# Spreading the attention-times-values product of each tile group over four points in the following group's schedule

A Trainium2 kernel in raw Bass, reviewed for correctness before it was run.

## The reference

~~~python
import numpy as np
import jax
import jax.numpy as jnp
def _softmax(x, axis=-1):
    return jax.nn.softmax(x, axis=axis)
def _gelu(x):
    return jax.nn.gelu(x, approximate=True)
def _silu(x):
    return jax.nn.silu(x)
def _sigmoid(x):
    return jax.nn.sigmoid(x)
def _layernorm(x, axis=-1, eps=1e-05):
    m = jnp.mean(x, axis=axis, keepdims=True)
    v = jnp.var(x, axis=axis, keepdims=True)
    return (x - m) / jnp.sqrt(v + eps)
def _scatter_add(tgt, idx, src, axis=0):
    return tgt.at[idx].add(src)
def _segment_sum(src, seg, n):
    return jax.ops.segment_sum(src, seg, n)
kernel_name = 'mk_adj_resnorm_d4_adj_r2_ac0af1'
def setup_inputs(seed: int=0):
    np.random.seed(seed)
    _w = jnp.asarray
    def _rec_inputs():
        import jax
        import jax.numpy as jnp
        _gk = jax.random.key(seed)
        x = -0.0003929 + 0.9999 * jax.random.normal(jax.random.fold_in(_gk, 1), (16, 512, 256), jnp.float32)
        _a = jax.random.bernoulli(jax.random.fold_in(_gk, 2), 0.03125, (512, 512))
        _a = jnp.logical_or(_a, jnp.swapaxes(_a, -1, -2))
        _a = jnp.logical_or(_a, jnp.eye(512, dtype=bool))
        _af = _a.astype(jnp.float32)
        _af = _af * jax.random.uniform(jax.random.fold_in(_gk, 3), (512, 512), jnp.float32, 0.05, 1)
        adj = _af
        return (x, adj)
    x, adj = _rec_inputs()
    def _L0_gnn_setup():
        import jax, jax.numpy as jnp
        import numpy as np
        B, N, F_IN, F_OUT = (16, 1024, 256, 256)
        key = jax.random.key(seed)
        k1, k2, k3 = jax.random.split(key, 3)
        x = jax.random.normal(k1, (B, N, F_IN), dtype=jnp.float32)
        adj = jax.random.uniform(k2, (N, N), dtype=jnp.float32)
        bound = np.sqrt(6.0 / F_OUT)
        weight = jax.random.uniform(k3, (F_IN, F_OUT), dtype=jnp.float32, minval=-bound, maxval=bound)
        bias = jnp.zeros((F_OUT,), dtype=jnp.float32)
        return {'x': x, 'adj': adj, 'weight': weight, 'bias': bias}
    _L0_gnn_all = _L0_gnn_setup()
    _L0_gnn_in = {k: v for k, v in _L0_gnn_all.items() if k in ('weight', 'bias')}
    del _L0_gnn_all
    def _L1_gnn_setup():
        import jax, jax.numpy as jnp
        import numpy as np
        B, N, D, H = (16, 1025, 256, 8)
        LN_EPS = 1e-05
        def _make_mask(key, n):
            n_proto = n - 1
            adj = jax.random.bernoulli(key, 0.03, (n_proto, n_proto)).astype(jnp.float32)
            adj = jnp.clip(adj + adj.T + jnp.eye(n_proto, dtype=jnp.float32), 0.0, 1.0)
            mask = jnp.zeros((n, n), dtype=jnp.float32)
            mask = mask.at[0, :].set(1.0).at[:, 0].set(1.0)
            mask = mask.at[1:, 1:].set(adj)
            return mask
        key = jax.random.key(seed)
        ks = jax.random.split(key, 7)
        s = 1.0 / np.sqrt(D)
        return {'x': jax.random.normal(ks[0], (B, N, D), dtype=jnp.float32), 'w_qkv': jax.random.uniform(ks[1], (D, 3 * D), dtype=jnp.float32, minval=-s, maxval=s), 'w_proj': jax.random.uniform(ks[2], (D, D), dtype=jnp.float32, minval=-s, maxval=s), 'b_proj': jnp.zeros((D,), dtype=jnp.float32), 'ln_gamma': jnp.ones((D,), dtype=jnp.float32), 'ln_beta': jnp.zeros((D,), dtype=jnp.float32), 'attn_mask': _make_mask(ks[3], N)}
    _L1_gnn_all = _L1_gnn_setup()
    _L1_gnn_in = {k: v for k, v in _L1_gnn_all.items() if k in ('w_qkv', 'w_proj', 'b_proj', 'ln_gamma', 'ln_beta')}
    del _L1_gnn_all
    def _L2_gnn_setup():
        import jax, jax.numpy as jnp
        import numpy as np
        B, N, D, T = (64, 128, 256, 3)
        def _lin(v, W, b):
            return jnp.einsum('...i,oi->...o', v, W) + b
        key = jax.random.key(seed)
        ks = jax.random.split(key, 12)
        s2 = 1.0 / np.sqrt(2 * D)
        s1 = 1.0 / np.sqrt(D)
        return {'x': jax.random.normal(ks[0], (B, N, D), jnp.float32), 'in_mat': jax.random.uniform(ks[1], (N, N), jnp.float32) / N, 'out_mat': jax.random.uniform(ks[2], (N, N), jnp.float32) / N, 'w3_w': jax.random.normal(ks[3], (D, 2 * D), jnp.float32) * s2, 'w3_b': jnp.zeros((D,), jnp.float32), 'u3_w': jax.random.normal(ks[4], (D, D), jnp.float32) * s1, 'u3_b': jnp.zeros((D,), jnp.float32), 'w4_w': jax.random.normal(ks[5], (D, 2 * D), jnp.float32) * s2, 'w4_b': jnp.zeros((D,), jnp.float32), 'w5_w': jax.random.normal(ks[6], (D, 2 * D), jnp.float32) * s2, 'w5_b': jnp.zeros((D,), jnp.float32), 'u5_w': jax.random.normal(ks[7], (D, D), jnp.float32) * s1, 'u5_b': jnp.zeros((D,), jnp.float32)}
    _L2_gnn_all = _L2_gnn_setup()
    _L2_gnn_in = {k: v for k, v in _L2_gnn_all.items() if k in ('w3_w', 'w3_b', 'u3_w', 'u3_b', 'w4_w', 'w4_b', 'w5_w', 'w5_b', 'u5_w', 'u5_b')}
    del _L2_gnn_all
    def _L3_gnn_setup():
        import jax, jax.numpy as jnp
        import numpy as np
        B, N, D, H = (4, 1024, 256, 8)
        HD = D // H
        key = jax.random.key(seed)
        ks = jax.random.split(key, 10)
        x = jax.random.normal(ks[0], (B, N, D), dtype=jnp.float32)
        adj = (jax.random.uniform(ks[1], (N, N)) < 0.1).astype(jnp.float32)
        s = 1.0 / np.sqrt(D)
        Wq = jax.random.normal(ks[2], (D, D), dtype=jnp.float32) * s
        Wk = jax.random.normal(ks[3], (D, D), dtype=jnp.float32) * s
        Wv = jax.random.normal(ks[4], (D, D), dtype=jnp.float32) * s
        Wo = jax.random.normal(ks[5], (D, D), dtype=jnp.float32) * s
        bq = jnp.zeros((D,), jnp.float32)
        bk = jnp.zeros((D,), jnp.float32)
        bv = jnp.zeros((D,), jnp.float32)
        bo = jnp.zeros((D,), jnp.float32)
        return {'x': x, 'adj': adj, 'Wq': Wq, 'bq': bq, 'Wk': Wk, 'bk': bk, 'Wv': Wv, 'bv': bv, 'Wo': Wo, 'bo': bo}
    _L3_gnn_all = _L3_gnn_setup()
    _L3_gnn_in = {k: v for k, v in _L3_gnn_all.items() if k in ('Wq', 'bq', 'Wk', 'bk', 'Wv', 'bv', 'Wo', 'bo')}
    del _L3_gnn_all
    return {'x': x, 'adj': adj, 'L0_gnn_weight': _L0_gnn_in['weight'], 'L0_gnn_bias': _L0_gnn_in['bias'], 'L1_gnn_w_qkv': _L1_gnn_in['w_qkv'], 'L1_gnn_w_proj': _L1_gnn_in['w_proj'], 'L1_gnn_b_proj': _L1_gnn_in['b_proj'], 'L1_gnn_ln_gamma': _L1_gnn_in['ln_gamma'], 'L1_gnn_ln_beta': _L1_gnn_in['ln_beta'], 'L2_gnn_w3_w': _L2_gnn_in['w3_w'], 'L2_gnn_w3_b': _L2_gnn_in['w3_b'], 'L2_gnn_u3_w': _L2_gnn_in['u3_w'], 'L2_gnn_u3_b': _L2_gnn_in['u3_b'], 'L2_gnn_w4_w': _L2_gnn_in['w4_w'], 'L2_gnn_w4_b': _L2_gnn_in['w4_b'], 'L2_gnn_w5_w': _L2_gnn_in['w5_w'], 'L2_gnn_w5_b': _L2_gnn_in['w5_b'], 'L2_gnn_u5_w': _L2_gnn_in['u5_w'], 'L2_gnn_u5_b': _L2_gnn_in['u5_b'], 'L3_gnn_Wq': _L3_gnn_in['Wq'], 'L3_gnn_bq': _L3_gnn_in['bq'], 'L3_gnn_Wk': _L3_gnn_in['Wk'], 'L3_gnn_bk': _L3_gnn_in['bk'], 'L3_gnn_Wv': _L3_gnn_in['Wv'], 'L3_gnn_bv': _L3_gnn_in['bv'], 'L3_gnn_Wo': _L3_gnn_in['Wo'], 'L3_gnn_bo': _L3_gnn_in['bo']}
def reference(x, adj, L0_gnn_weight, L0_gnn_bias, L1_gnn_w_qkv, L1_gnn_w_proj, L1_gnn_b_proj, L1_gnn_ln_gamma, L1_gnn_ln_beta, L2_gnn_w3_w, L2_gnn_w3_b, L2_gnn_u3_w, L2_gnn_u3_b, L2_gnn_w4_w, L2_gnn_w4_b, L2_gnn_w5_w, L2_gnn_w5_b, L2_gnn_u5_w, L2_gnn_u5_b, L3_gnn_Wq, L3_gnn_bq, L3_gnn_Wk, L3_gnn_bk, L3_gnn_Wv, L3_gnn_bv, L3_gnn_Wo, L3_gnn_bo):
    import jax
    import jax.numpy as jnp
    def _L0_gnn_ref(x, adj, weight, bias):
        import jax, jax.numpy as jnp
        import numpy as np
        B, N, F_IN, F_OUT = (16, 1024, 256, 256)
        deg = adj.sum(axis=1)
        deg_inv_sqrt = jnp.where(deg > 0, jax.lax.rsqrt(deg), 0.0)
        norm_adj = adj * deg_inv_sqrt[:, None] * deg_inv_sqrt[None, :]
        support = jnp.einsum('bni,io->bno', x, weight)
        output = jnp.einsum('nm,bmo->bno', norm_adj, support)
        return output + bias
    def _L1_gnn_ref(x, w_qkv, w_proj, b_proj, ln_gamma, ln_beta, attn_mask):
        import jax, jax.numpy as jnp
        import numpy as np
        B, N, D, H = (16, 1025, 256, 8)
        LN_EPS = 1e-05
        def _make_mask(key, n):
            n_proto = n - 1
            adj = jax.random.bernoulli(key, 0.03, (n_proto, n_proto)).astype(jnp.float32)
            adj = jnp.clip(adj + adj.T + jnp.eye(n_proto, dtype=jnp.float32), 0.0, 1.0)
            mask = jnp.zeros((n, n), dtype=jnp.float32)
            mask = mask.at[0, :].set(1.0).at[:, 0].set(1.0)
            mask = mask.at[1:, 1:].set(adj)
            return mask
        b, n, d = x.shape
        hd = d // H
        scale = hd ** (-0.5)
        qkv = (x @ w_qkv).reshape(b, n, 3, H, hd).transpose(2, 0, 3, 1, 4)
        q, k, v = (qkv[0], qkv[1], qkv[2])
        attn = jnp.einsum('bhnd,bhmd->bhnm', q, k) * scale
        attn = jnp.where(attn_mask[None, None] == 0, -jnp.inf, attn)
        attn = jax.nn.softmax(attn, axis=-1)
        o = jnp.einsum('bhnm,bhmd->bhnd', attn, v).transpose(0, 2, 1, 3).reshape(b, n, d)
        o = o @ w_proj + b_proj
        mu = jnp.mean(o, axis=-1, keepdims=True)
        var = jnp.mean(jnp.square(o - mu), axis=-1, keepdims=True)
        ln = (o - mu) * jax.lax.rsqrt(var + LN_EPS) * ln_gamma + ln_beta
        return o + ln
    def _L2_gnn_ref(x, in_mat, out_mat, w3_w, w3_b, u3_w, u3_b, w4_w, w4_b, w5_w, w5_b, u5_w, u5_b):
        import jax, jax.numpy as jnp
        import numpy as np
        B, N, D, T = (64, 128, 256, 3)
        def _lin(v, W, b):
            return jnp.einsum('...i,oi->...o', v, W) + b
        h = x
        for _ in range(T):
            a_in = jnp.einsum('nm,bmd->bnd', in_mat, h)
            a_out = jnp.einsum('nm,bmd->bnd', out_mat, h)
            av = jnp.concatenate([a_in, a_out], axis=-1)
            z = jax.nn.sigmoid(_lin(av, w3_w, w3_b) + _lin(h, u3_w, u3_b))
            r = jax.nn.sigmoid(_lin(av, w4_w, w4_b) + _lin(h, u3_w, u3_b))
            hv = jnp.tanh(_lin(av, w5_w, w5_b) + _lin(r * h, u5_w, u5_b))
            h = (1.0 - z) * h + z * hv
        return h
    def _L3_gnn_ref(x, adj, Wq, bq, Wk, bk, Wv, bv, Wo, bo):
        import jax, jax.numpy as jnp
        import numpy as np
        B, N, D, H = (4, 1024, 256, 8)
        HD = D // H
        b, n, d = x.shape
        q = (x @ Wq + bq).reshape(b, n, H, HD)
        k = (x @ Wk + bk).reshape(b, n, H, HD)
        v = (x @ Wv + bv).reshape(b, n, H, HD)
        scores = jnp.einsum('bqhd,bkhd->bhqk', q, k) / jnp.sqrt(jnp.float32(HD))
        scores = scores + (1.0 - adj)[None, None, :, :] * -1000000000.0
        attn = jax.nn.softmax(scores, axis=-1)
        out = jnp.einsum('bhqk,bkhd->bqhd', attn, v).reshape(b, n, d)
        return out @ Wo + bo
    x = _layernorm(x + _L0_gnn_ref(x, adj, L0_gnn_weight, L0_gnn_bias), axis=-1)
    x = _layernorm(x + _L1_gnn_ref(x, L1_gnn_w_qkv, L1_gnn_w_proj, L1_gnn_b_proj, L1_gnn_ln_gamma, L1_gnn_ln_beta, adj), axis=-1)
    x = _layernorm(x + _L2_gnn_ref(x, adj, adj, L2_gnn_w3_w, L2_gnn_w3_b, L2_gnn_u3_w, L2_gnn_u3_b, L2_gnn_w4_w, L2_gnn_w4_b, L2_gnn_w5_w, L2_gnn_w5_b, L2_gnn_u5_w, L2_gnn_u5_b), axis=-1)
    x = _layernorm(x + _L3_gnn_ref(x, adj, L3_gnn_Wq, L3_gnn_bq, L3_gnn_Wk, L3_gnn_bk, L3_gnn_Wv, L3_gnn_bv, L3_gnn_Wo, L3_gnn_bo), axis=-1)
    return x
_drawn_inputs = setup_inputs
def setup_inputs(seed=0):
    import zlib
    import numpy as np
    out = dict(_drawn_inputs(seed))
    spreads = {'L0_gnn_bias': (0.0, 0.1),
     'L1_gnn_b_proj': (0.0, 0.1),
     'L1_gnn_ln_gamma': (1.0, 0.2),
     'L1_gnn_ln_beta': (0.0, 0.1),
     'L2_gnn_w3_b': (0.0, 0.38),
     'L2_gnn_u3_b': (0.0, 0.329),
     'L2_gnn_w4_b': (0.0, 2.0),
     'L2_gnn_w5_b': (0.0, 0.1),
     'L2_gnn_u5_b': (0.0, 0.1),
     'L3_gnn_bq': (0.0, 0.1),
     'L3_gnn_bk': (0.0, 0.1),
     'L3_gnn_bv': (0.0, 0.1),
     'L3_gnn_bo': (0.0, 0.1)}
    factors = {}
    for name, (base, spread) in spreads.items():
        noise = np.random.default_rng([zlib.crc32(name.encode()), seed]).standard_normal(out[name].shape)
        drawn = base * np.exp(spread * noise) if base else spread * noise
        out[name] = jnp.asarray(drawn.astype(out[name].dtype))
    for name, factor in factors.items():
        out[name] = (out[name] * factor).astype(out[name].dtype)
    return out
~~~

## The kernel before

This version passed the check below.

Parts that the change does not touch are left out, as marked.

~~~python
from contextlib import ExitStack
import concourse.bass as bass
from concourse import mybir
F32 = mybir.dt.float32
F32R = mybir.dt.float32r
BF16 = mybir.dt.bfloat16
ALU = mybir.AluOpType
ACT = mybir.ActivationFunctionType
AX_X = mybir.AxisListType.X
P = 128
BANKS = 8
STREAMS = 2
LN_EPS = 1e-5
MASKED = 3e38
FAR = 1e9
GRU_STEPS = 3
LEAD = 3
P_RING = 4
SPARE = 32
HI, LO = 0, 1
PLAN = [
    [(('scale', 0), 0), (('ax', 0), 0), (('scale', 1), 0), (('w0', 0), 0), (('ax', 1), 0), (('norm0', 0), 0),
     (('x1T', 0), 0), (('w0', 1), 0), (('qkv', 1, 0), 0)],
    [(None, 0), (('norm0', 1), 2), (('x1T', 1), 3), (('qkv', 1, 1), 2)],
    [(None, 4), (('proj1', 0), 2), (('norm_o', 0), 2), (('norm1', 0), 2), (('x2T', 0), 3),
     (('adj_h', 0, 0), 3), (('gates', 0, 0), 3), (('update', 0, 0), 2), (('blend', 0, 0, 0), 2),
     (('blend', 0, 1, 0), 3)],
    [(('hT', 0, 0), 0), (('proj1', 1), 0), (('adj_h', 1, 0), 0), (('norm_o', 1), 0), (('gates', 1, 0), 0),
     (('norm1', 1), 0), (('update', 1, 0), 0), (('blend', 1, 0, 0), 0), (('blend', 1, 1, 0), 0),
     (('x2T', 1), 0), (('adj_h', 0, 1), 0), (('hT', 1, 0), 0), (('gates', 0, 1), 0), (('blend', 0, 0, 1), 0),
     (('adj_h', 2, 0), 0), (('update', 0, 1), 0), (('blend', 0, 1, 1), 0), (('gates', 2, 0), 0),
     (('hT', 0, 1), 0), (('update', 2, 0), 0), (('adj_h', 1, 1), 0), (('blend', 2, 0, 0), 0),
     (('blend', 2, 1, 0), 0), (('gates', 1, 1), 0), (('hT', 2, 0), 0), (('update', 1, 1), 0),
     (('norm2', 0), 0), (('x3T', 0), 0), (('blend', 1, 0, 1), 0), (('blend', 1, 1, 1), 0), (('qkv', 3, 0), 0),
     (('hT', 1, 1), 0)],
    [(None, 1), (('adj_h', 2, 1), 2), (('gates', 2, 1), 2), (('update', 2, 1), 1), (('blend', 2, 0, 1), 2),
     (('blend', 2, 1, 1), 2), (('hT', 2, 1), 4), (('norm2', 1), 3), (('x3T', 1), 3), (('qkv', 3, 1), 0)],
    [(None, 4), (('proj3', 0), 3), (('norm3', 0), 0)],
]
class Signal:
    ROUND = 16
    def __init__(self, sem, steps):
        self.sem, self.steps, self.next = sem, list(steps), 0
        self.total = -(-len(self.steps) // self.ROUND) * self.ROUND
    def value(self, i):
        return self.total if i == len(self.steps) - 1 else i + 1
    def at(self, step, it):
        return it * self.total + self.value(self.steps.index(step))
    def raised_by(self, instruction, step):
        i = self.next
        assert self.steps[i] == step, (self.sem, self.steps[i], step)
        instruction.then_inc(self.sem, self.value(i) - (self.value(i - 1) if i else 0))
        self.next = (i + 1) % len(self.steps)
def attention_step(layer, t, tiles, per_group):
    step = [("attend", layer, "scores", t + LEAD)] if t + LEAD < tiles else []
    step.append(("attend", layer, "transpose", t))
    if t % per_group == 2 and t >= per_group:
        step.append(("attend", layer, "values", t // per_group - 1))
    if t == tiles - 1:
        step.append(("attend", layer, "values", t // per_group))
    return step
def weave(steps, chain):
    out, n = [], 0
    for unit, follow in chain:
        if unit:
            out.append(unit)
        for step in steps[n:n + follow]:
            out += step
        n += follow
    for step in steps[n:]:
        out += step
    return out
def adj_resnorm_kernel(nc, x, adj, w0, b0, wqkv, wproj, bproj, gamma, beta, w3, w3b, u3, u3b, w4, w4b,
                       w5, w5b, u5, u5b, wq, bq, wk, bk, wv, bv, wo, bo, out):
    B, N, D = x.shape
    H = 8
    HD = D // H
    NT = N // P
    FT = D // P
    HG = P // HD
    G = H // HG
    HALVES = 2
    QH = N // HALVES
    QT = QH // P
    PASSES = B // STREAMS
    SCALE = float(HD) ** -0.5
    GROUP = HG * QT
    GROUPS = G * HALVES
    TILES = GROUPS * GROUP
    ALL = STREAMS * TILES
    js = range(STREAMS)
    steps = {n: [attention_step(n, t, ALL, GROUP) for t in range(ALL)] for n in (1, 3)}
    ahead = {n: [("attend", n, "scores", t) for t in range(LEAD)] for n in (1, 3)}
    before, first, second, between, third, fourth = PLAN
    SCHEDULE = [unit for unit, _ in before] + ahead[1] + weave(steps[1][:TILES], first)
    SCHEDULE += weave(steps[1][TILES:], second) + [unit for unit, _ in between] + ahead[3]
    SCHEDULE += weave(steps[3][:TILES], third) + weave(steps[3][TILES:], fourth)
    SCHEDULE += [("proj3", 1), ("norm3", 1)]
    on_bank = [[] for _ in range(BANKS)]
    bank_of, is_open, at = {}, set(), 0
    def take(*name):
        nonlocal at
        while at in is_open:
            at = (at + 1) % BANKS
        on_bank[at].append(name)
        bank_of[name] = at
        at = (at + 1) % BANKS
    for unit in SCHEDULE:
        kind, j = unit[0], unit[-1]
        if kind in ("ax", "x1T", "x2T", "x3T", "w0", "proj1", "proj3"):
            take(kind, j, 0), take(kind, j, 1)
        elif kind == "qkv":
            for what in "qkv":
                take(what, unit[1], j, 0), take(what, unit[1], j, 1)
        elif kind == "attend":
            take(unit[2], unit[1], unit[3])
        elif kind in ("adj_h", "hT"):
            what = f"{kind[0]}{unit[1]}"
            take(what, j, 0), take(what, j, 1)
        elif kind == "gates":
            for what in (f"z{unit[1]}", f"r{unit[1]}", f"c{unit[1]}"):
                take(what, j, 0), take(what, j, 1)
            is_open |= {bank_of[what, j, 0], bank_of[what, j, 1]}
        elif kind == "update":
            is_open -= {bank_of[f"c{unit[1]}", j, o] for o in range(2)}
    col, at = {}, 0
    for name in ("w0", "q1", "k1", "v1", "o1", "q3", "k3", "v3", "o3", "w3", "w4", "w5", "u3", "u5"):
        col[name] = at
        at += D
    WC = at
    PLAIN = col["w3"]
    x_v = x.rearrange("b (t p) d -> b p t d", p=P)
    out_v = out.rearrange("b (t p) d -> b p t d", p=P)
    with ExitStack() as ctx:
        def sb(name, shape, dt=F32):
            return ctx.enter_context(nc.sbuf_tensor(name, shape, dt))
        def sem(name):
            return ctx.enter_context(nc.semaphore(name))
        bank = [ctx.enter_context(nc.psum_tensor(f"bank{i}", [P, 512], F32)) for i in range(BANKS)]
        W = sb("W", [P, 2, FT, WC], F32R)
# ... lines 141 to 148 left out
        eps = sb("eps", [P, NT])
        ones = sb("ones", [P, QT * HG])
        spare = sb("spare", [P, SPARE])
        res = [sb(f"res{j}", [P, NT, D]) for j in js]
# ... lines 153 to 161 left out
        PT = sb("PT", [P, 2 * HG * NT * QH])
        probs = sb("probs", [P, P_RING, N])
        least = sb("least", [P, P_RING])
        sums = sb("sums", [P, 2, QT * HG])
        recip = sb("recip", [P, 2, QT * HG])
        rsum = sb("rsum", [P, QT, HG * HD])
        o32 = sb("o32", [P, 2, QH])
        pt_v = PT[:, :].rearrange("p (b h k q) -> p b h k q", b=2, h=HG, k=NT)
        v_v = [vh[j][:, :].rearrange("p (t d) -> p t d", t=NT) for j in js]
        h_v = [vh[j][:, :].rearrange("p (f n) -> p f n", f=FT) for j in js]
        nat = [qn[j][:, :, :].rearrange("p s (t d) -> p s t d", t=NT) for j in js]
        q_v = [qn[j][:, :, :].rearrange("p s (g n) -> p s g n", g=G) for j in js]
        in_PT = [PT[:, i * FT * N:(i + 1) * FT * N].rearrange("p (f n) -> p f n", f=FT) for i in range(2)]
        def tz(s, j):
            return in_PT[0] if (j == 1 and s < GRU_STEPS - 1) else gate_z32
        def tr(s, j):
            return in_PT[1] if (j == 1 and s < GRU_STEPS - 1) else gate_t32
# ... lines 179 to 244 left out
        def last_read(kind, *at):
# ... lines 246 to 266 left out
            return of[at[0]], f"{kind}{at[1]}"
        def place(*name):
            return bank[bank_of[name]]
        def wait_free(pe, it, *name):
            uses = on_bank[bank_of[name]]
            n = uses.index(name)
            if n:
                sig, step = last_read(*uses[n - 1])
                pe.wait_ge(sig.sem, sig.at(step, it))
        def fill(instruction, *name):
            full[bank_of[name]].raised_by(instruction, name)
        def wait_full(eng, it, *name):
# ... lines 279 to 286 left out
        RAW_LOADS = 16 * (3 + 2 + 7 + 6 + 7)
        PREP_DVE = 18 + NT + 5
        DVE_MARKS = STREAMS * (5 * NT + NT + NT // 2 + GRU_STEPS * 2 * FT)
        @block.sync
        def _(sp):
            def raw_load(dst, src, **how):
                sp.dma_start(dst, src, **how).then_inc(raw_loaded, 16)
            sp.dma_start(adj_n[:, :, :], adj.rearrange("(t p) m -> p t m", p=P)).then_inc(adj_loaded, 16)
            for i, w in enumerate((w3, w4, w5)):
# ... lines 296 to 324 left out
        def _(pool):
# ... lines 326 to 361 left out
            def hT(s, j, it):
# ... lines 363 to 368 left out
                else:
                    rstds(j, "n2", it)
            def attend(layer, what, t, it):
                if what == "transpose" and t % GROUP == GROUP - 1:
                    g = t // GROUP
                    pool.wait_ge(recip_ready.sem, recip_ready.at(f"{layer}.{g}", it))
                    if g:
                        wait_full(pool, it, "values", layer, g - 1)
                    i = pool.tensor_tensor(rsum[:, :, :].rearrange("p q (h d) -> p (q h) d", h=HG),
                                           recip[:, g % 2, :].unsqueeze(2).broadcast_to([P, QT * HG, HD]),
                                           ones[:, :].unsqueeze(2).broadcast_to([P, QT * HG, HD]), ALU.mult)
                    rsum_ready.raised_by(i, f"{layer}.{g}")
            with pool.Fori(0, PASSES) as it:
                for unit in SCHEDULE:
                    kind, args = unit[0], unit[1:]
                    if kind == "scale":
                        scale(*args, it)
                    elif kind == "w0":
                        rstds(*args, "n0", it)
                    elif kind == "qkv":
                        qkv(*args, it)
                    elif kind == "attend":
                        attend(*args, it)
                    elif kind == "proj1":
                        proj1(*args, it)
# ... lines 394 to 400 left out
        def _(act):
# ... lines 402 to 412 left out
            act.wait_ge(prep_dve, PREP_DVE)
            def evacuate_hi(j, it, name, steps, dst, bias=0.0):
                for i in range(2):
                    wait_full(act, it, *name, i)
                    b = bias if isinstance(bias, float) else bias[:, i:i + 1]
                    k = act.activation(dst(i), place(*name, i)[:, :], ACT.Identity, bias=b)
                    sig, step = steps(i)
                    sig.raised_by(k, step)
            def featured(j, it, name, tag):
                evacuate_hi(j, it, (name, j), lambda i: (feat_hi[j], f"{tag}{i}"), lambda i: feat[j][:, HI, i, :])
            def qkv(layer, j, it):
                for kind, dst in (("q", q_v[j]), ("k", ka[j])):
                    b = 0.0 if layer == 1 else cols[:, 0 if kind == "q" else 1, :]
                    evacuate_hi(j, it, (kind, layer, j), lambda i: (qk_hi[j], f"{kind}{layer}{i}"),
                                lambda i: dst[:, HI, i, :], bias=b)
            def attend(layer, what, t, it):
                if what == "scores":
                    j, g, half, h, q = tile_of(t)
                    grp = t // GROUP
                    act.wait_ge(shifted.sem, shifted.at(f"{layer}.{t}", it))
                    p = probs[:, t % P_RING, :]
                    k = act.activation(p, p, ACT.Exp, bias=least[:, t % P_RING:t % P_RING + 1], scale=-1.0,
                                       accum_out=sums[:, grp % 2, q * HG + h:q * HG + h + 1])
                    exped.raised_by(k, f"{layer}.{t}")
                elif what == "transpose":
                    if t % 2 == 0:
                        move_pt(act, layer, t, it)
                else:
                    j, gh = divmod(t, GROUPS)
                    sl = slice(gh % HALVES * QH, (gh % HALVES + 1) * QH)
                    wait_full(act, it, "values", layer, t)
                    k = act.activation(o32[:, t % 2, :], place("values", layer, t)[:, QH:2 * QH], ACT.Copy)
                    rb_ready.raised_by(k, f"{layer}.{t}")
                    act.wait_ge(o32_ready.sem, o32_ready.at(f"{layer}.{t}", it))
                    k = act.activation(feat[j][:, HI, gh // HALVES, sl], o32[:, t % 2, :], ACT.Copy)
                    feat_hi[j].raised_by(k, f"o{layer}{gh}")
            def move_pt(eng, layer, t, it):
                j, g, half, h, q = tile_of(t)
                grp = t // GROUP
                wait_full(eng, it, "transpose", layer, t)
                if grp >= 2:
                    wait_full(eng, it, "values", layer, grp - 2)
                dst = pt_v[:, grp % 2, h, :, q * P:(q + 1) * P]
                src = place("transpose", layer, t)[:, :].rearrange("p (k q) -> p k q", k=NT)
                k = eng.activation(dst, src, ACT.Copy)
                pt_act.raised_by(k, f"{layer}.{t}")
            def scale(j, it):
                act.wait_ge(x_loaded[j], it * 16 + 16)
                for t in range(NT):
                    k = act.activation(nat[j][:, HI, t, :], res[j][:, t, :], ACT.Copy, scale=dinv[:, 0, t:t + 1])
                    nat_hi[j].raised_by(k, f"x{t}")
            def x2T(j, it):
                for f in range(FT):
                    wait_full(act, it, "x2T", j, f)
                    k = act.activation(h_v[j][:, f, :], place("x2T", j, f)[:, :], ACT.Copy)
                    state[j].raised_by(k, f"x2_{f}")
                    k = act.activation(feat[j][:, HI, f, :], place("x2T", j, f)[:, :], ACT.Copy)
                    feat_hi[j].raised_by(k, f"x2{f}")
                k = act.activation(nat[j][:, HI, :, :], res[j][:, :, :], ACT.Copy)
                nat_hi[j].raised_by(k, "rows2")
            def gates(s, j, it):
                for kind, dst, c, sig in (("r", tr(s, j), 4, gate_r[j]), ("z", tz(s, j), 2, gate_z[j])):
                    for f in range(FT):
                        wait_full(act, it, f"{kind}{s}", j, f)
                        k = act.activation(dst[:, f, :], place(f"{kind}{s}", j, f)[:, :], ACT.Tanh,
                                           bias=cols[:, c, f:f + 1], scale=0.5)
                        sig.raised_by(k, f"{kind}{s}{f}")
# ... lines 480 to 483 left out
            def update(s, j, it):
                for f in range(FT):
                    wait_full(act, it, f"c{s}", j, f)
                    k = act.activation(tr(s, j)[:, f, :], place(f"c{s}", j, f)[:, :], ACT.Tanh, bias=cols[:, 5, f:f + 1])
                    cand[j].raised_by(k, f"c{s}{f}")
            def hT(s, j, it):
                if s < GRU_STEPS - 1:
                    for tp in range(NT // 2):
                        wait_full(act, it, f"h{s}", j, tp)
                        k = act.activation(nat[j][:, HI, 2 * tp:2 * tp + 2, :],
                                           place(f"h{s}", j, tp)[:, :].rearrange("p (t d) -> p t d", t=2), ACT.Copy)
                        nat_hi[j].raised_by(k, f"h{s}{tp}")
                    for f in range(FT):
# ... lines 497 to 522 left out
        def _(dve):
# ... lines 524 to 568 left out
            def wait_mark(m, it):
                dve.wait_ge(dve_mark, it * DVE_MARKS + m)
            def evacuate_lo(j, it, name, steps, dst, hi, bias=None):
                for i in range(2):
                    hi_sig, lo_sig, step = steps(i)
# ... lines 574 to 584 left out
            def moments(j, it, tag, tp, src, written):
                ms = []
                for t in (2 * tp, 2 * tp + 1):
                    step = f"{tag}{t}" if written is not o_ready[j] else f"o{tp}"
                    dve.wait_ge(written.sem, written.at(step, it))
                    ms.append(mark(dve.bn_stats(stats[j][:, t, :], src[:, t, :])))
                for t, m in zip((2 * tp, 2 * tp + 1), ms):
                    wait_mark(m, it)
# ... lines 593 to 602 left out
            def qkv(layer, j, it):
                for kind, buf, r in (("q", q_v[j], 0), ("k", ka[j], 1)):
                    evacuate_lo(j, it, (kind, layer, j), lambda i: (qk_hi[j], qk_lo[j], f"{kind}{layer}{i}"),
                                lambda i: buf[:, LO, i, :], lambda i: buf[:, HI, i, :],
                                bias=None if layer == 1 else cols[:, r, :])
                for tp in range(NT // 2):
                    wait_full(dve, it, "v", layer, j, tp)
                    src = place("v", layer, j, tp)[:, :].rearrange("p (t d) -> p t d", t=2)
                    dst = v_v[j][:, 2 * tp:2 * tp + 2, :]
                    if layer == 1:
                        k = dve.tensor_copy(dst, src)
                    else:
                        k = dve.tensor_tensor(dst, src, wide(4, 2), ALU.add)
                    v_ready[j].raised_by(k, f"v{layer}{tp}")
            def attend(layer, what, t, it):
                if what == "scores":
                    j, g, half, h, q = tile_of(t)
                    mask = mask1 if layer == 1 else mask3
                    wait_full(dve, it, "scores", layer, t)
                    if t >= P_RING:
                        wait_full(dve, it, "transpose", layer, t - P_RING)
                    apart()
                    k = dve.tensor_tensor_reduce(
                        out=probs[:, t % P_RING, :], in0=place("scores", layer, t)[:, :],
                        in1=mask[:, half * QT + q, :], scale=1.0, scalar=3.4e38, op0=ALU.add, op1=ALU.min,
                        accum_out=least[:, t % P_RING:t % P_RING + 1])
                    shifted.raised_by(k, f"{layer}.{t}")
                elif what == "transpose":
                    j, g, half, h, q = tile_of(t)
                    grp = t // GROUP
                    if t % 2:
                        wait_full(dve, it, "transpose", layer, t)
                        if grp >= 2:
                            wait_full(dve, it, "values", layer, grp - 2)
                        k = dve.tensor_copy(pt_v[:, grp % 2, h, :, q * P:(q + 1) * P],
                                            place("transpose", layer, t)[:, :].rearrange("p (k q) -> p k q", k=NT))
                        pt_dve.raised_by(k, f"{layer}.{t}")
                    if t % GROUP == GROUP - 1:
                        dve.wait_ge(exped.sem, exped.at(f"{layer}.{t}", it))
                        k = dve.reciprocal(recip[:, grp % 2, :], sums[:, grp % 2, :])
                        recip_ready.raised_by(k, f"{layer}.{grp}")
                else:
                    j, gh = divmod(t, GROUPS)
                    sl = slice(gh % HALVES * QH, (gh % HALVES + 1) * QH)
                    dve.wait_ge(rb_ready.sem, rb_ready.at(f"{layer}.{t}", it))
                    k = dve.tensor_tensor(o32[:, t % 2, :], place("values", layer, t)[:, 0:QH], o32[:, t % 2, :],
                                          ALU.mult)
                    o32_ready.raised_by(k, f"{layer}.{t}")
                    dve.wait_ge(feat_hi[j].sem, feat_hi[j].at(f"o{layer}{gh}", it))
                    k = dve.tensor_tensor(feat[j][:, LO, gh // HALVES, sl], o32[:, t % 2, :],
                                          feat[j][:, HI, gh // HALVES, sl].bitcast(F32), ALU.subtract)
                    feat_lo[j].raised_by(k, f"o{layer}{gh}")
            def residual(j, it, name, tag, after):
                dve.wait_ge(*after)
                for tp in range(NT // 2):
                    wait_full(dve, it, name, j, tp)
                    for i, t in enumerate((2 * tp, 2 * tp + 1)):
                        k = dve.tensor_tensor(res[j][:, t, :], place(name, j, tp)[:, i * D:(i + 1) * D],
                                              res[j][:, t, :], ALU.add)
                        summed[j].raised_by(k, f"{tag}{t}")
                    moments(j, it, tag, tp, res[j], summed[j])
            def scale(j, it):
                for t in range(NT):
                    dve.wait_ge(nat_hi[j].sem, nat_hi[j].at(f"x{t}", it))
                    k = dve.scalar_tensor_tensor(nat[j][:, LO, t, :], res[j][:, t, :], dinv[:, 0, t:t + 1],
                                                 nat[j][:, HI, t, :].bitcast(F32), ALU.mult, ALU.subtract)
                    nat_lo[j].raised_by(k, f"x{t}")
            def w0_norm(j, it):
                dve.wait_ge(biased[j].sem, biased[j].at("b0", it))
                for tp in range(NT // 2):
                    wait_full(dve, it, "w0", j, tp)
                    for i, t in enumerate((2 * tp, 2 * tp + 1)):
                        k = dve.scalar_tensor_tensor(res[j][:, t, :], place("w0", j, tp)[:, i * D:(i + 1) * D],
                                                     dinv[:, 0, t:t + 1], res[j][:, t, :], ALU.mult, ALU.add)
                        summed[j].raised_by(k, f"n0{t}")
                    moments(j, it, "n0", tp, res[j], summed[j])
            def proj1(j, it):
                for tp in range(NT // 2):
                    sl = slice(2 * tp, 2 * tp + 2)
                    wait_full(dve, it, "proj1", j, tp)
                    k = dve.tensor_tensor(v_v[j][:, sl, :],
                                          place("proj1", j, tp)[:, :].rearrange("p (t d) -> p t d", t=2),
                                          wide(1, 2), ALU.add)
                    o_ready[j].raised_by(k, f"o{tp}")
                for tp in range(NT // 2):
                    moments(j, it, "no", tp, v_v[j], o_ready[j])
                dve.wait_ge(biased[j].sem, biased[j].at("beta", it))
                for tp in range(NT // 2):
                    sl = slice(2 * tp, 2 * tp + 2)
                    o_added[j, tp] = mark(dve.tensor_tensor(res[j][:, sl, :], res[j][:, sl, :], v_v[j][:, sl, :],
                                                            ALU.add))
            def norm_o(j, it):
                for tp in range(NT // 2):
# ... lines 696 to 698 left out
                    for t in (2 * tp, 2 * tp + 1):
                        ms.append(mark(dve.scalar_tensor_tensor(v_v[j][:, t, :], v_v[j][:, t, :], mv[j][:, t, 0:1],
                                                                rows[:, 2, :], ALU.subtract, ALU.mult)))
                    for t, m in zip((2 * tp, 2 * tp + 1), ms):
# ... lines 703 to 776 left out
        def _(pe):
            pe.wait_ge(prep_pool, 5)
            pe.wait_ge(adj_loaded, 16)
            for m in range(NT):
                for t in range(NT):
                    k = pe.transpose(bank[m][:, t * P:(t + 1) * P], adj_n[:, t, m * P:(m + 1) * P], ident[:, :])
                k.then_inc(prep_pe, 1)
            pe.wait_ge(prep_dve, 11 + NT)
            for i in range(5):
                w = raw_w[i] if i < 3 else raw_u[i - 3]
# ... lines 787 to 791 left out
                k.then_inc(prep_pe, 1)
            pe.wait_ge(prep_dve, PREP_DVE)
            def product(dst, a, b, start, stop):
                pe.matmul(dst, a(HI), b(LO), start=start, stop=False)
                pe.matmul(dst, a(HI), b(HI), start=False, stop=False)
                return pe.matmul(dst, a(LO), b(HI), start=False, stop=stop)
            def wait_sig(sig, step, it):
                pe.wait_ge(sig.sem, sig.at(step, it))
            def weight(name, kt, o=None):
                c = col[name]
                if o is None:
                    return lambda s: W[:, s, kt, c:c + D]
                return lambda s: W[:, s, kt, c + o * P:c + (o + 1) * P]
            def adj_product(j, it, name, steps):
                for f in range(FT):
                    wait_free(pe, it, name, j, f)
                    for m in range(NT):
                        if f == 0:
                            for step in steps[m]:
                                wait_sig(nat_lo[j], step, it)
                        k = product(place(name, j, f)[:, :], lambda s: nat[j][:, s, m, f * P:(f + 1) * P],
                                    lambda s: adjT[:, s, m, :], m == 0, m == NT - 1)
                    fill(k, name, j, f)
            def row_product(it, name, src, w, waits):
                for tp in range(NT // 2):
                    wait_free(pe, it, *name, tp)
                    for sig, step in waits(tp):
                        wait_sig(sig, step, it)
                    for i in range(2):
                        t = 2 * tp + i
                        for kt in range(FT):
                            k = product(place(*name, tp)[:, i * D:(i + 1) * D],
                                        lambda s: src[:, s, kt, t * P:(t + 1) * P], weight(w, kt),
                                        kt == 0, kt == FT - 1)
                    fill(k, *name, tp)
            def col_product(dst, src, w, o, start, stop):
                for kt in range(FT):
                    k = product(dst, weight(w, kt, o), lambda s: src[:, s, kt, :], start and kt == 0,
                                stop and kt == FT - 1)
                return k
            def rows_to_features(j, it, name, tag):
                for f in range(FT):
                    wait_free(pe, it, name, j, f)
                    for t in range(NT):
                        if f == 0:
                            wait_sig(norm_ready[j], f"{tag}{t}", it)
                        k = pe.transpose(place(name, j, f)[:, t * P:(t + 1) * P], res[j][:, t, f * P:(f + 1) * P],
                                         ident[:, :])
                    fill(k, name, j, f)
            def qkv(layer, j, it):
                wait_sig(feat_lo[j], f"x{layer}{FT - 1}", it)
                for kind in "qk":
                    for g in range(G):
                        wait_free(pe, it, kind, layer, j, g)
                        fill(col_product(place(kind, layer, j, g)[:, :], feat[j], f"{kind}{layer}", g, True, True),
                             kind, layer, j, g)
                row_product(it, ("v", layer, j), feat[j], f"v{layer}", lambda tp: ())
            def attend(layer, what, t, it):
                wait_free(pe, it, what, layer, t)
                dst = place(what, layer, t)
                if what == "scores":
                    j, g, half, h, q = tile_of(t)
                    if t % TILES == 0:
                        wait_sig(qk_lo[j], f"k{layer}{G - 1}", it)
                    rs = slice(HD * h, HD * (h + 1))
                    cs = slice((half * QT + q) * P, (half * QT + q + 1) * P)
                    k = product(dst[:, :], lambda s: q_v[j][rs, s, g, cs], lambda s: ka[j][rs, s, g, :],
                                True, True)
                elif what == "transpose":
                    wait_sig(exped, f"{layer}.{t}", it)
                    for m in range(NT):
                        k = pe.transpose(dst[:, m * P:(m + 1) * P], probs[:, t % P_RING, m * P:(m + 1) * P],
                                         ident[:, :])
                else:
                    j, gh = divmod(t, GROUPS)
                    g = gh // HALVES
                    last = (t + 1) * GROUP - 1
                    if gh == 0:
                        wait_sig(v_ready[j], f"v{layer}{NT // 2 - 1}", it)
                    wait_sig(rsum_ready, f"{layer}.{t}", it)
                    for q in range(QT):
                        pe.transpose(dst[:, QH + q * P:QH + (q + 1) * P], rsum[:, q, :], ident[:, :])
                    wait_sig(pt_act, f"{layer}.{last - 1}", it)
                    wait_sig(pt_dve, f"{layer}.{last}", it)
                    for m in range(NT):
                        for h in range(HG):
                            c = (g * HG + h) * HD
                            k = pe.matmul(dst[h * HD:(h + 1) * HD, 0:QH], v_v[j][:, m, c:c + HD],
                                          pt_v[:, t % 2, h, m, :], start=(m == 0), stop=(m == NT - 1))
                fill(k, what, layer, t)
            def gates(s, j, it):
                for kind in "zr":
                    for o in range(FT):
                        wait_free(pe, it, f"{kind}{s}", j, o)
                        if kind == "z" and o == 0:
                            if s == 0:
                                wait_sig(feat_lo[j], f"x2{FT - 1}", it)
                            else:
                                wait_sig(gru_lo[j], f"h{s - 1}{FT - 1}", it)
                        col_product(place(f"{kind}{s}", j, o)[:, :], feat[j], "u3", o, True, False)
                wait_sig(qk_lo[j], f"a{s}{FT - 1}", it)
                for kind, w in (("r", "w4"), ("z", "w3")):
                    for o in range(FT):
                        fill(col_product(place(f"{kind}{s}", j, o)[:, :], ka[j], w, o, False, True),
                             f"{kind}{s}", j, o)
                for o in range(FT):
                    wait_free(pe, it, f"c{s}", j, o)
                    col_product(place(f"c{s}", j, o)[:, :], ka[j], "w5", o, True, False)
            def update(s, j, it):
                wait_sig(gru_lo[j], f"r{s}{FT - 1}", it)
                for o in range(FT):
                    fill(col_product(place(f"c{s}", j, o)[:, :], feat[j], "u5", o, False, True), f"c{s}", j, o)
            def hT(s, j, it):
                for tp in range(NT // 2):
                    wait_free(pe, it, f"h{s}", j, tp)
                    for f in range(FT):
                        if tp == 0:
                            wait_sig(new_h[j], f"h{s}{f}", it)
                        for i in range(2):
                            t = 2 * tp + i
                            k = pe.transpose(place(f"h{s}", j, tp)[:, i * D + f * P:i * D + (f + 1) * P],
                                             h_v[j][:, f, t * P:(t + 1) * P], ident[:, :])
                    fill(k, f"h{s}", j, tp)
            with pe.Fori(0, PASSES) as it:
                for unit in SCHEDULE:
                    kind, args = unit[0], unit[1:]
                    if kind == "ax":
                        adj_product(*args, it, "ax", [[f"x{t}"] for t in range(NT)])
                    elif kind == "w0":
                        j, = args
                        row_product(it, ("w0", j), feat[j], "w0",
                                    lambda tp: [(feat_lo[j], f"ax{FT - 1}")] if tp == 0 else ())
                    elif kind in ("x1T", "x2T", "x3T"):
                        rows_to_features(*args, it, kind, {"x1T": "n0", "x2T": "n1", "x3T": "n2"}[kind])
                    elif kind == "qkv":
                        qkv(*args, it)
                    elif kind == "attend":
                        attend(*args, it)
                    elif kind in ("proj1", "proj3"):
                        j, = args
                        row_product(it, (kind, j), feat[j], f"o{kind[-1]}",
                                    lambda tp: [(feat_lo[j], f"o{kind[-1]}{GROUPS - 2 + tp}")])
                    elif kind == "adj_h":
                        s, j = args
                        adj_product(j, it, f"a{s}", [["rows2"]] + [[]] * (NT - 1) if s == 0 else
                                    [[f"h{s - 1}{t // 2}"] for t in range(NT)])
                    elif kind == "gates":
# ... lines 939 to 943 left out
_INS = ['x', 'adj', 'L0_gnn_weight', 'L0_gnn_bias', 'L1_gnn_w_qkv', 'L1_gnn_w_proj', 'L1_gnn_b_proj',
# ... lines 945 to 947 left out
def kernel(**inputs):
# ... lines 949 to 954 left out
    for name in _INS:
        a = _np.ascontiguousarray(inputs[name])
        arrays[f"in_{name}_dram"] = a
        args.append(nc.dram_tensor(f"in_{name}_dram", a.shape, _mybir.dt.from_np(a.dtype), kind="ExternalInput").ap())
    shape = inputs["x"].shape
    args.append(nc.dram_tensor("out_dram", shape, _mybir.dt.float32, kind="ExternalOutput").ap())
# ... lines 961 to 964 left out
~~~

## The change

The attention output product for a group of eight tiles used to be one long burst on the tensor engine, issued two tiles into the next group. The change cuts it into four parts, one per 128-key chunk, issued after tiles 1, 3, 5 and 7 of the next group through `VALUES_BEHIND`, so score and transpose work can run between the parts. The group's PSUM bank is held out of the rotation from `values0` to `LAST_VALUES`. ScalarE and VectorE evacuate it once, at the last part.

~~~diff
--- before.py
+++ after.py
@@ -17,8 +17,10 @@
 LEAD = 3
 P_RING = 4
 SPARE = 32
 HI, LO = 0, 1
+VALUES_BEHIND = (1, 3, 5, 7)
+LAST_VALUES = f"values{len(VALUES_BEHIND) - 1}"
 PLAN = [
     [(('scale', 0), 0), (('ax', 0), 0), (('scale', 1), 0), (('w0', 0), 0), (('ax', 1), 0), (('norm0', 0), 0),
      (('x1T', 0), 0), (('w0', 1), 0), (('qkv', 1, 0), 0)],
     [(None, 0), (('norm0', 1), 2), (('x1T', 1), 3), (('qkv', 1, 1), 2)],
@@ -53,12 +55,13 @@
         self.next = (i + 1) % len(self.steps)
 def attention_step(layer, t, tiles, per_group):
     step = [("attend", layer, "scores", t + LEAD)] if t + LEAD < tiles else []
     step.append(("attend", layer, "transpose", t))
-    if t % per_group == 2 and t >= per_group:
-        step.append(("attend", layer, "values", t // per_group - 1))
+    if t >= per_group and t % per_group in VALUES_BEHIND:
+        part = VALUES_BEHIND.index(t % per_group)
+        step.append(("attend", layer, f"values{part}", t // per_group - 1))
     if t == tiles - 1:
-        step.append(("attend", layer, "values", t // per_group))
+        step += [("attend", layer, f"values{part}", t // per_group) for part in range(len(VALUES_BEHIND))]
     return step
 def weave(steps, chain):
     out, n = [], 0
     for unit, follow in chain:
@@ -111,10 +114,16 @@
             take(kind, j, 0), take(kind, j, 1)
         elif kind == "qkv":
             for what in "qkv":
                 take(what, unit[1], j, 0), take(what, unit[1], j, 1)
+        elif kind == "attend" and unit[2] in ("scores", "transpose"):
+            take(unit[2], unit[1], unit[3])
         elif kind == "attend":
-            take(unit[2], unit[1], unit[3])
+            if unit[2] == "values0":
+                take("values", unit[1], unit[3])
+                is_open.add(bank_of["values", unit[1], unit[3]])
+            if unit[2] == LAST_VALUES:
+                is_open.discard(bank_of["values", unit[1], unit[3]])
         elif kind in ("adj_h", "hT"):
             what = f"{kind[0]}{unit[1]}"
             take(what, j, 0), take(what, j, 1)
         elif kind == "gates":
@@ -436,9 +445,9 @@
                     exped.raised_by(k, f"{layer}.{t}")
                 elif what == "transpose":
                     if t % 2 == 0:
                         move_pt(act, layer, t, it)
-                else:
+                elif what == LAST_VALUES:
                     j, gh = divmod(t, GROUPS)
                     sl = slice(gh % HALVES * QH, (gh % HALVES + 1) * QH)
                     wait_full(act, it, "values", layer, t)
                     k = act.activation(o32[:, t % 2, :], place("values", layer, t)[:, QH:2 * QH], ACT.Copy)
@@ -640,9 +649,9 @@
                     if t % GROUP == GROUP - 1:
                         dve.wait_ge(exped.sem, exped.at(f"{layer}.{t}", it))
                         k = dve.reciprocal(recip[:, grp % 2, :], sums[:, grp % 2, :])
                         recip_ready.raised_by(k, f"{layer}.{grp}")
-                else:
+                elif what == LAST_VALUES:
                     j, gh = divmod(t, GROUPS)
                     sl = slice(gh % HALVES * QH, (gh % HALVES + 1) * QH)
                     dve.wait_ge(rb_ready.sem, rb_ready.at(f"{layer}.{t}", it))
                     k = dve.tensor_tensor(o32[:, t % 2, :], place("values", layer, t)[:, 0:QH], o32[:, t % 2, :],
@@ -846,8 +855,11 @@
                         fill(col_product(place(kind, layer, j, g)[:, :], feat[j], f"{kind}{layer}", g, True, True),
                              kind, layer, j, g)
                 row_product(it, ("v", layer, j), feat[j], f"v{layer}", lambda tp: ())
             def attend(layer, what, t, it):
+                if what.startswith("values"):
+                    values(layer, t, int(what[-1]), it)
+                    return
                 wait_free(pe, it, what, layer, t)
                 dst = place(what, layer, t)
                 if what == "scores":
                     j, g, half, h, q = tile_of(t)
@@ -861,25 +873,29 @@
                     wait_sig(exped, f"{layer}.{t}", it)
                     for m in range(NT):
                         k = pe.transpose(dst[:, m * P:(m + 1) * P], probs[:, t % P_RING, m * P:(m + 1) * P],
                                          ident[:, :])
-                else:
-                    j, gh = divmod(t, GROUPS)
-                    g = gh // HALVES
-                    last = (t + 1) * GROUP - 1
+                fill(k, what, layer, t)
+            def values(layer, t, m, it):
+                j, gh = divmod(t, GROUPS)
+                g = gh // HALVES
+                last = (t + 1) * GROUP - 1
+                dst = place("values", layer, t)
+                if m == 0:
+                    wait_free(pe, it, "values", layer, t)
                     if gh == 0:
                         wait_sig(v_ready[j], f"v{layer}{NT // 2 - 1}", it)
                     wait_sig(rsum_ready, f"{layer}.{t}", it)
                     for q in range(QT):
                         pe.transpose(dst[:, QH + q * P:QH + (q + 1) * P], rsum[:, q, :], ident[:, :])
                     wait_sig(pt_act, f"{layer}.{last - 1}", it)
                     wait_sig(pt_dve, f"{layer}.{last}", it)
-                    for m in range(NT):
-                        for h in range(HG):
-                            c = (g * HG + h) * HD
-                            k = pe.matmul(dst[h * HD:(h + 1) * HD, 0:QH], v_v[j][:, m, c:c + HD],
-                                          pt_v[:, t % 2, h, m, :], start=(m == 0), stop=(m == NT - 1))
-                fill(k, what, layer, t)
+                for h in range(HG):
+                    c = (g * HG + h) * HD
+                    k = pe.matmul(dst[h * HD:(h + 1) * HD, 0:QH], v_v[j][:, m, c:c + HD],
+                                  pt_v[:, t % 2, h, m, :], start=(m == 0), stop=(m == NT - 1))
+                if m == NT - 1:
+                    fill(k, "values", layer, t)
             def gates(s, j, it):
                 for kind in "zr":
                     for o in range(FT):
                         wait_free(pe, it, f"{kind}{s}", j, o)
~~~

## The check

The check is the build for the chip, then a run in the instruction-level simulator with its race detector on. The run must end, and the outputs must be finite and agree with the reference within bounds. The ways it can end:

A. it passes
B. a data race: two accesses to the same memory (SBUF, PSUM or DRAM) that nothing orders, a PSUM bank conflict among them
C. a semaphore race: a wait that different increments can meet, or an increment or clear that is not ordered with a wait and can change what the wait sees
D. deadlock or hang: instructions wait on each other for ever, whether the build finds the cycle, the simulator stops, or the run times out
E. NaN or inf turns up in an output or on the way
F. wrong values: finite, but they differ from the reference by more than the check allows
G. a read of memory that was never written or still holds another tile's data, or an access out of bounds
H. the build refuses the kernel: no space, an operand or instruction that the hardware rules do not allow, or a check of the builder such as low-precision accumulation
I. the chip stops the program with an error

## The review, before the run

Sizes: NT=4, QT=2, HG=4, GROUP=8, GROUPS=4, TILES=32 per stream, ALL=64, PASSES=8. `VALUES_BEHIND` has four entries, equal to NT, so part m is key chunk m.

**Checked and found safe**
- Values bank: taken at `values0` and kept in `is_open` until `LAST_VALUES`. No other name lands on it between, so `fill(k, "values", layer, t)` matches the `on_bank` order.
- Bank count: at most two `c` banks of the other stream plus one values bank are open. The five left hold `gates`' four simultaneously open z and r banks, and c may wrap onto a filled z bank.
- Accumulation: `start=(m == 0)` clears bits only in quadrant h of that bank. The Trainium skill's PSUM page says clearing touches bits and not data, so the transposed `rsum` half survives and later parts add.
- `PT`: two buffers. Writers for group g wait for values g-2, now filled at tile 8(g-1)+7, before group g starts.
- `rsum`: one buffer. Pool writes group g at tile 8g+7 after `wait_full(pool, it, "values", layer, g - 1)`. PE issues that fill right after transpose 8g+7, and it needs nothing from rsum g. At tile 63, values 6 closes before `values0` of 7 asks for `rsum_ready`.
- `o32`: slots alternate, and ScalarE writes a slot for group t only after the values fill of group t, which PE issues after its `pt_dve` wait for a tile that VectorE moves after its last read of that slot.
- First use of a bank in a pass has no wait (`if n:`), but the first `ax` waits for `nat_lo`. That signal follows all PSUM reads of the previous pass on VectorE and, through `nat_hi`, on ScalarE.

**Where the shift meets the rest of the schedule**

The last part of group g now runs at tile 8(g+1)+7; the whole product used to run at 8(g+1)+2. Every consumer of a group's output must come after that point in PE order.

The consumer is the projection, which waits for `(feat_lo[j], f"o{kind[-1]}{GROUPS - 2 + tp}")`. For tp=1 this is step `o13`, raised by VectorE when it evacuates values group 3, the last group of stream 0.

The third row of `PLAN` is not in the diff: `[(None, 4), (('proj1', 0), 2), ...`. `weave` emits four steps, t=32 to 35, and then `proj1` of stream 0.
- Before: values of group 3 came at t=34 (34 % 8 == 2), inside those four steps.
- After: its parts fall at t=33, 35, 37 and 39, so `proj1` stands before parts 2 and 3.

PE trace:
1. It issues `values0` (t=33) and `values1` (t=35) of group 3, then enters `proj1` 0.
2. For tp=0 it waits for `o12`. Group 2 finished at t=31, so it proceeds and fills.
3. For tp=1 it waits for `o13`. VectorE raises that only in its `LAST_VALUES` branch, after `rb_ready` from ScalarE, which waits for values 3 to be full.
4. That fill is the m=3 matmul at t=39, behind PE's own wait. PE executes in order and never reaches it.

VectorE runs the same SCHEDULE and stops in `proj1` at `wait_full(dve, it, "proj1", j, tp)` for tp=1. Nothing can break the cycle. It occurs in the first pass. The last row, `[(None, 4), (('proj3', 0), 3), ...`, repeats the fault in layer 3.

**Would something fail earlier?** The `raised_by` order assertion holds for `feat_lo`: `x2T` 0 comes after t=41, so `o13` at t=39 still precedes it in emission. VectorE's tp=0 write to `v_v[0][:, 0:2, :]` follows a PE fill issued after parts 0 and 1 read those rows, so it is ordered. No NaN or unwritten read is exposed before the stop.

The place that deserves the least trust is the unchanged `(None, 4)` ahead of `proj1` and `proj3`.

Chances: A 2, B 2, C 1, D 92, E 0, F 1, G 0, H 2, I 0.

Forecast: D

## The result

The version deadlocked.

~~~text
DeadlockException: Deadlock detected!
simulate(): machine quiescent with 41 timeline(s) still parked — deadlock:
  core 0 I-207: parked on SemWait { wait: SyncWait { sync_type: semaphore, id: 137, ant_name: Some("var_ready0"), wait_mode: sem_ge_reg, wait_value: None, wait_reg: Some("Pool_tmp_192") }, receive_overhead_ns: 35 }
  core 0 I-209: parked on DeviceAcquire { device: Engine { engine: Pool, component: WAIT_STAGE }, role: OTHER, parts: DeviceParts { mask: 65535, mode: 0 } }
  core 0 I-211: parked on DeviceAcquire { device: Engine { engine: Pool, component: WAIT_STAGE }, role: OTHER, parts: DeviceParts { mask: 65535, mode: 0 } }
  core 0 I-213: parked on DeviceAcquire { device: Engine { engine: Pool, component: WAIT_STAGE }, role: OTHER, parts: DeviceParts { mask: 65535, mode: 0 } }
  core 0 I-2142: parked on SemWait { wait: SyncWait { sync_type: semaphore, id: 103, ant_name: Some("bank3_full"), wait_mode: sem_ge_reg, wait_value: None, wait_reg: Some("DVE_tmp_2117") }, receive_overhead_ns: 11 }
  core 0 I-215: parked on DeviceAcquire { device: Engine { engine: Pool, component: WAIT_STAGE }, role: OTHER, parts: DeviceParts { mask: 65535, mode: 0 } }
  core 0 I-4362: parked on DeviceAcquire { device: Engine { engine: PE, component: WAIT_STAGE }, role: OTHER, parts: DeviceParts { mask: 65535, mode: 0 } }
  core 0 I-4362: parked on SemWait { wait: SyncWait { sync_type: semaphore, id: 125, ant_name: Some("feat_lo0"), wait_mode: sem_ge_reg, wait_value: None, wait_reg: Some("PE_tmp_4359") }, receive_overhead_ns: 29 }
  core 0 I-4363: parked on DeviceAcquire { device: Engine { engine: PE, component: WAIT_STAGE }, role: OTHER, parts: DeviceParts { mask: 65535, mode: 0 } }
  core 0 I-4364: parked on DeviceAcquire { device: Engine { engine: PE, component: WAIT_STAGE }, role: OTHER, parts: DeviceParts { mask: 65535, mode: 0 } }
  core 0 I-4365: parked on DeviceAcquire { device: Engine { engine: PE, component: WAIT_STAGE }, role: OTHER, parts: DeviceParts { mask: 65535, mode: 0 } }
  core 0 I-4366: parked on DeviceAcquire { device: Engine { engine: PE, component: WAIT_STAGE }, role: OTHER, parts: DeviceParts { mask: 65535, mode: 0 } }
  core 0 I-4367: parked on DeviceAcquire { device: Engine { engine: PE, component: WAIT_STAGE }, role: OTHER, parts: DeviceParts { mask: 65535, mode: 0 } }
  core 0 I-4368: parked on DeviceAcquire { device: Engine { engine: PE, component: WAIT_STAGE }, role: OTHER, parts: DeviceParts { mask: 65535, mode: 0 } }
[cut]
~~~

## The repair

A later version passed the same check. Against the failing version:

~~~diff
--- before.py
+++ after.py
@@ -18,32 +18,32 @@
 P_RING = 4
 SPARE = 32
 HI, LO = 0, 1
 VALUES_BEHIND = (1, 3, 5, 7)
 LAST_VALUES = f"values{len(VALUES_BEHIND) - 1}"
 PLAN = [
     [(('scale', 0), 0), (('ax', 0), 0), (('scale', 1), 0), (('w0', 0), 0), (('ax', 1), 0), (('norm0', 0), 0),
      (('x1T', 0), 0), (('w0', 1), 0), (('qkv', 1, 0), 0)],
     [(None, 0), (('norm0', 1), 2), (('x1T', 1), 3), (('qkv', 1, 1), 2)],
-    [(None, 4), (('proj1', 0), 2), (('norm_o', 0), 2), (('norm1', 0), 2), (('x2T', 0), 3),
+    [(None, 9), (('proj1', 0), 2), (('norm_o', 0), 2), (('norm1', 0), 2), (('x2T', 0), 3),
      (('adj_h', 0, 0), 3), (('gates', 0, 0), 3), (('update', 0, 0), 2), (('blend', 0, 0, 0), 2),
      (('blend', 0, 1, 0), 3)],
     [(('hT', 0, 0), 0), (('proj1', 1), 0), (('adj_h', 1, 0), 0), (('norm_o', 1), 0), (('gates', 1, 0), 0),
      (('norm1', 1), 0), (('update', 1, 0), 0), (('blend', 1, 0, 0), 0), (('blend', 1, 1, 0), 0),
      (('x2T', 1), 0), (('adj_h', 0, 1), 0), (('hT', 1, 0), 0), (('gates', 0, 1), 0), (('blend', 0, 0, 1), 0),
      (('adj_h', 2, 0), 0), (('update', 0, 1), 0), (('blend', 0, 1, 1), 0), (('gates', 2, 0), 0),
      (('hT', 0, 1), 0), (('update', 2, 0), 0), (('adj_h', 1, 1), 0), (('blend', 2, 0, 0), 0),
      (('blend', 2, 1, 0), 0), (('gates', 1, 1), 0), (('hT', 2, 0), 0), (('update', 1, 1), 0),
      (('norm2', 0), 0), (('x3T', 0), 0), (('blend', 1, 0, 1), 0), (('blend', 1, 1, 1), 0), (('qkv', 3, 0), 0),
      (('hT', 1, 1), 0)],
     [(None, 1), (('adj_h', 2, 1), 2), (('gates', 2, 1), 2), (('update', 2, 1), 1), (('blend', 2, 0, 1), 2),
      (('blend', 2, 1, 1), 2), (('hT', 2, 1), 4), (('norm2', 1), 3), (('x3T', 1), 3), (('qkv', 3, 1), 0)],
-    [(None, 4), (('proj3', 0), 3), (('norm3', 0), 0)],
+    [(None, 9), (('proj3', 0), 3), (('norm3', 0), 0)],
 ]
 class Signal:
     ROUND = 16
     def __init__(self, sem, steps):
         self.sem, self.steps, self.next = sem, list(steps), 0
         self.total = -(-len(self.steps) // self.ROUND) * self.ROUND
     def value(self, i):
         return self.total if i == len(self.steps) - 1 else i + 1
     def at(self, step, it):
~~~

## Which parts matter

Each of these was run through the same check:

- only the part of the repair at lines 27 to 27 (from `[(None, 4), (('proj1', 0), 2), (('norm_o', 0), 2), (('norm1', 0), 2), `) of the failing version: deadlocked, as before
- only the part of the repair at lines 40 to 40 (from `[(None, 4), (('proj3', 0), 3), (('norm3', 0), 0)],`) of the failing version: deadlocked, as before

## Why

**The fault.** The change moves the end of a group's values product from tile 2 to tile 7 of the next group. It leaves the place of the projection that consumes the product unchanged.

With `GROUP` 8, `GROUPS` 4 and `TILES` 32, the last group of stream 0 is group 3, tiles 24 to 31. Before the change, `t % per_group == 2` put its whole product at t=34. With `VALUES_BEHIND = (1, 3, 5, 7)`, its four parts stand at t=33, 35, 37 and 39.

The row `[(None, 4), (('proj1', 0), 2), ...` makes `weave` emit t=32 to 35 and then `proj1` of stream 0. In `SCHEDULE`, `proj1` now stands after `values1` and before `values2` and `values3`.

**The cycle, in code order.**
- The waiter on PE comes first. In `proj1`, tp=0 waits for `o12`. Group 2 completed at t=31, so this wait can be met. At tp=1, PE waits for `feat_lo` step `o13`.
- The holder comes later on PE. The `fill(k, "values", layer, t)` for group 3 sits at m=3, at t=39.
- `o13` is raised only in VectorE's `LAST_VALUES` branch, also at t=39. That branch needs `rb_ready` from ScalarE, which waits for that fill.
- PE therefore waits for work that it has to start itself later. VectorE meets `proj1` first as well and stops at `wait_full(dve, it, "proj1", j, tp)` with tp=1.

**The message.** The entry for I-4362 is parked on `feat_lo0` with `PE_tmp_4359`. VectorE's I-2142 is parked on `bank3_full`.

The bank number can be counted. The `before` row ends with `at` back at bank 0. Following `take` through t=31, with each values bank skipped while it is open, leaves bank 1 next.
- t=32 takes banks 1 and 2.
- t=33 takes 3 and 4, and group 3's values take 5.
- t=34 takes 6 and 7, and t=35 takes 0 and 1.
- `proj1` of stream 0 takes 2 and 3.

So `bank3_full` fits tp=1 of `proj1`. VectorE being past tp=0 means PE filled bank 2, which puts PE at the `o13` wait.

Pool's wait on `var_ready0` fits a follower of the stalled VectorE. The lines that raise that signal are left out.

**The repair.** `(None, 9)` in the two rows emits t=32 to 40 before `proj1` and `proj3`. The last part at t=39 then precedes its consumer. The dependency itself is put in order and no wait is removed, so this is a cure and does not merely silence the check.

Both rows are needed, as the runs show: either row alone still deadlocked. `proj3` repeats the pattern with step `o33`. Where each single-row run stopped is not printed. By the same arithmetic, the run with only line 27 should stop at `proj3`, and the run with only line 40 at `proj1`.

By the count above, 8 in place of 9 would already put the part at t=39 ahead of the projection (not run).

The bank reservation through `is_open`, the per-part `values` function and the `LAST_VALUES` branches stand unchanged in the passing version.

**Not settled.** The wait values are in registers and the message is cut. The loop trip and ScalarE's stopping place are therefore not shown.

## On a chip

The fault would hang a chip too (not run): the same PE instruction stream would wait on a semaphore whose raise depends on a later matmul of that stream. This rests on the order in the code and on the Trainium skill's TensorE page, which says that only weight loads are pulled ahead while matmuls stay in program order. Its page on debugging hangs lists unsatisfiable semaphore waits as a cause.

## The review in hindsight

The review was right in both cause and letter. The deciding step was to stop reading the changed lines and look for every consumer of the product that had moved: "Every consumer of a group's output must come after that point in PE order." It then placed the four parts at t=33, 35, 37 and 39 against the four steps of `(None, 4)`, which shows the inversion without any run.

It also predicted the VectorE stop in `proj1` at tp=1, and the printed `bank3_full` fits that. It named `proj3` as a second instance, which the single-row runs bear out: repairing either row alone still deadlocked.

The review did not count the bank of the stalled projection. That count would have given a checkable bank number in advance, but it was not needed for the conclusion.

## What to carry to other kernels

When a product is split or delayed in a static schedule shared by in-order engines, find each consumer that waits for its last piece. Count whether the schedule still places that consumer after the piece. Counts such as `(None, 4)` can encode the old timing without naming the dependency, so they need recounting even when the diff does not touch them. Look for every row with the same pattern: here repairing one of the two rows still deadlocked.
